# A change to a kernel

A Trainium2 kernel in raw Bass. Each change is traced through the code before it is run; then its result is given, and at the end why.

## The inputs

From the reference program:

~~~python
kernel_name = 'mk_adaln_ffn_d4_seqx_r8_4fa4eb'
~~~

The reference program's inputs, by name, type and shape:

~~~text
x: float32 [64, 32, 512]
cond_128: float32 [64, 128]
fside_S_0: float32 [32]
L0_cond_weight: float32 [32, 8, 9]
L0_cond_c_weight: float32 [32, 128]
L0_ffn_W_org: float32 [512, 512]
L0_ffn_lora_down: float32 [8, 512, 64]
L0_ffn_lora_up: float32 [8, 64, 512]
L0_ffn_lora_keys: float32 [8, 128]
L0_ffn_Wq: float32 [128, 512]
L1_cond_W0: float32 [128, 128]
L1_cond_b0: float32 [128]
L1_cond_W1: float32 [128, 128]
L1_cond_b1: float32 [128]
L1_cond_W2: float32 [128, 8]
L1_cond_b2: float32 [8]
L1_cond_weight: float32 [8, 32, 32, 1]
L1_cond_bias_k: float32 [8, 32]
L1_ffn_A_w: float32 [512, 512]
L1_ffn_B_w: float32 [512, 512]
L1_ffn_Wq_w: float32 [16, 512]
L1_ffn_keys: float32 [64, 16]
L2_cond_weight: float32 [32, 8, 9]
L2_cond_c_weight: float32 [32, 128]
L2_ffn_W: float32 [512, 512]
L2_ffn_b: float32 [512]
L2_ffn_A: float32 [512, 32]
L2_ffn_Bmat: float32 [32, 512]
L2_ffn_LiMEs: float32 [8, 32]
L3_cond_W0: float32 [128, 128]
L3_cond_b0: float32 [128]
L3_cond_W1: float32 [128, 128]
L3_cond_b1: float32 [128]
L3_cond_W2: float32 [128, 8]
L3_cond_b2: float32 [8]
L3_cond_weight: float32 [8, 32, 32, 1]
L3_cond_bias_k: float32 [8, 32]
L3_ffn_W: float32 [512, 512]
L3_ffn_bias: float32 [512]
L3_ffn_A: float32 [16, 16, 512]
L3_ffn_Bf: float32 [16, 512, 16]
L3_ffn_coeffs: float32 [16]
L3_ffn_scales: float32 [16]
~~~

## The kernel

This version passes the check below. Parts that the changes do not touch are left out, as marked.

~~~python
from contextlib import ExitStack
import concourse.bass as bass
from concourse import mybir
ALU = mybir.AluOpType
ACT = mybir.ActivationFunctionType
AX = mybir.AxisListType
F32 = mybir.dt.float32
F32R = mybir.dt.float32r
P = 128
B, S, D = 64, 32, 512
R, M = 4, 128
TB = P // S
NT = B // TB
G = 4
NG = NT // G
GB = G * TB
CG = 4
CO = S // CG
E0 = 8
K1 = 8
E1, RANK1 = 64, 8
Z2, E2 = 32, 8
ZS = 3 * Z2
SLICES = ZS + 2 * E2
EPS = 1e-6
WARM_UP = 8
TAKEN = -3.0e38
def columns(*sizes):
    starts = [0]
    for n in sizes:
        starts.append(starts[-1] + n)
    return starts
# ... lines 33 to 36 left out
def build(nc, t_in, out, scratch, scratch_agg, scratch_bias):
    ctx = ExitStack()
    with ctx:
        def sb(name, shape, dt=F32):
            return ctx.enter_context(nc.sbuf_tensor(name, shape, dt))
        def sem(name):
            return ctx.enter_context(nc.semaphore(name))
        WA_at = -(-nc.sbuf_base // 32) * 32
        WA = [[sb(f"wa{j}_{h}", [P, 4, D], F32R) for h in ("hi", "lo")] for j in range(3)]
        WB_at = -(-nc.sbuf_base // 32) * 32
        WB = [[sb(f"wb{j}_{h}", [P, 4, D], F32R) for h in ("hi", "lo")] for j in range(2)]
# ... lines 48 to 51 left out
        ST = [sb(f"st_{h}", [P, G, D], F32R) for h in ("hi", "lo")]
        def over(name, shape, at, room_at, room, dt=F32):
            size = 4
            for n in shape[1:]:
                size *= n
            assert at + size <= room
            return nc.alloc_sbuf_tensor_at(name, shape, dt, offset=room_at + at)
        def over_wb(name, shape, at):
            return over(name, shape, at, WB_at, 4 * 4 * D * 4)
        def over_st(name, shape, at):
            return over(name, shape, at, ST_at, 2 * G * D * 4)
        def over_up(name, shape, at, dt=F32):
            return over(name, shape, WA_ROOM + at, WA_at, 3 * WA_ROOM // 2, dt)
        KB = 1024
        WA_ROOM = 2 * 2 * 4 * D * 4
# ... lines 67 to 85 left out
        sl_ring = over_up("sl_ring", [SLICES, G * P], 6 * KB)
        lg = over_up("lg", [P, 8, NT, E2], 8 * KB)
        anc = over_up("anc", [P, NT, 2 * E2], 12 * KB)
# ... lines 89 to 91 left out
        F = sb("F", [P, G, D])
        YB = [[sb(f"y{j}_{h}", [P, R, G * P], F32R) for h in ("hi", "lo")] for j in range(2)]
        Y = YB[0]
        xf_at = -(-nc.sbuf_base // 32) * 32
        xf = sb("xf", [P, G, TB, M + 2])
        ZP = over("zp_r", [ZS + 2, G * P], 0, xf_at, G * D * 4, F32R)
        BM = over("bmat_r", [ZS + 2, D], 2 * KB, xf_at, G * D * 4, F32R)
        conv_w = [sb(f"conv{j}", [P, 3, R * CO]) for j in range(2)]
        ctx_w = sb("ctx_w", [P, 2, CG, R * CO])
        fside = sb("fside", [P, CG])
        agg = sb("agg", [P, NT, S])
        sc_p = sb("sc_p", [GB, E0, 64])
        stage = sb("stage", [P, 2, D])
        cst = sb("cst", [P, C_ALL])
        ident = cst[:, C_IDENT:C_IDENT + P]
        ones = sb("ones", [1, P])
        ctx_b = sb("ctx_b", [P, 2, CG, NT])
        bias_t = sb("bias_t", [P, 2, NT])
        kq0 = sb("kq0", [P, R, E0])
        KQ1 = sb("kq1", [P, R, 2 * E1], F32R)
        SLW = [sb(f"slice_{h}", [P, R, SLICES], F32R) for h in ("hi", "lo")]
        bias3 = sb("bias3", [P, D])
        act_table = sb("act_table", [1, 1])
        att_nm = sb("att_nm", [B, 2])
        att_e = sb("att_e", [B, 2, K1])
        att_s = sb("att_s", [B, 2])
        att_r = sb("att_r", [B, 2])
        att = sb("att", [B, 2, K1])
        attT = sb("attT", [K1, 2, B])
        ysum = sb("ysum", [P, R, GB])
        sc_nm = sb("sc_nm", [GB, 1])
        sc_e = sb("sc_e", [GB, E0])
        sc_s = sb("sc_s", [GB, 1])
        sc_r = sb("sc_r", [GB, 1])
        coef = sb("coef", [P, 4, GB])
        top = sb("top", [P, G, 2, 8])
        g_nm = sb("g_nm", [P, G])
        g_s = sb("g_s", [P, G])
        g_r = sb("g_r", [P, G])
        amax = sb("amax", [P, 2])
        amax_all = sb("amax_all", [P, 2])
        ascale = sb("ascale", [P, 2])
        arecip = sb("arecip", [P, 2])
        lgs = sb("lgs", [P, 4, NT])
        e3w = sb("e3w", [P, 2])
        pb = [ctx.enter_context(nc.psum_tensor(f"bank{i}", [P, D], F32)) for i in range(8)]
        NAMES = """cst_in setup_in setup2_in kernels_in conv0_in conv2_in org_in dn_in up_in x_in stage_in w2s_in
            agg_stored agg_in out_done spill_done b3_in
            ones_set border_set kq1_zero conv_w ctx_w ctx_ps ctx_ready xf_in fside_in
            tables_ps kq0_sb kq1_hi kq1_lo delta_slice_sb slice_w_hi slice_w_lo bias3_added gelu_table
            hid_ps hid_sb att_ps att_max att_exp att_inv att_ready attT_ps attT_sb
            bias_ps bias_sb agg_ps agg_sb org_lo raw_hi raw_lo
            y_ps y_f yt_ps mt_ps y_hi y_lo ysum_done
            sc0_ps sc0_max sc0_exp sc0_inv coef_p coef_ps coef_sb h_ps h_f h_hi h_lo ff_ps x_new
            stage_hi stage_lo
            sct_ps sct_sb sc1_ps sc1_sb top_a took_a top_b took_b top_neg gate_exp gate_sum gate_ready
            z_ps zg_f zt_ps zt_hi zt_lo
            sl_ps sl_sb z2_sb anc_ps anc_sb anc_max anc_all anc_eps anc_inv
            lg_step lg_exp lg_sig w_ready wT_ps wT_sb pm_ps zp_ready zp_hi zp_lo ones2_set bm_hi bm_lo bm_m bm_ready delta_ps delta_new
            e3_ready b3_ready w3_ps w3_f w3_hi w3_lo""".split()
        s = {n: sem(n) for n in NAMES}
        block = ctx.enter_context(nc.Block())
        def upto(layer, i, t):
            return G * i + (layer * NT + t + 1)
        def xf_bytes(layer, i):
            return 16 * G * i + 16 * G * (layer // 2 * NG + 1)
        def mix_bank(i):
            return 4 + i if i else 0
        def alone(eng):
            eng.wait_ge(s["cst_in"], 16)
        def x_tile(i, t):
            return x[:, bass.ds(i * G + t, 1), :].rearrange("p a n -> p (a n)")
        def y_of(layer, i):
            return YB[i % 2] if layer >= 2 else Y
        def conv_view(v):
            return v.rearrange("p (b r o) -> p r b o", b=TB, r=R)
        def y_view(v, t):
            return v[:, :, t * P:(t + 1) * P].rearrange("p r (b o) -> p r b o", b=TB)
        @block.sync
        def _(sp):
# ... lines 172 to 189 left out
            def next_xhat(i):
                sp.wait_ge(s["y_ps"], upto(0, i, G - 1))
                for t in range(G):
                    sp.dma_start(xf[:, t, :, 1:M + 1], xh_dram[bass.ds(i * G + (G + t), 1)].rearrange("a p b m -> (a p) b m"))\
                        .then_inc(s["xf_in"], 16)
            def stage1_in(i, first=False):
                if first:
                    sp.wait_ge(s["conv_w"], 2 * CG)
                else:
                    sp.wait_ge(s["stage_lo"], 2 * i)
                for j, w in enumerate((a1_dram, b1_dram)):
                    sp.dma_start(stage[:, j], w[:, bass.ds(i, 1), :].rearrange("p a n -> p (a n)")).then_inc(s["stage_in"], 16)
            next_xhat(0)
            sp.wait_ge(s["agg_sb"], 4)
# ... lines 204 to 216 left out
            with sp.Fori(0, NG - 1) as i:
                sp.wait_ge(s["stage_lo"], i + 2 * NG)
                sp.dma_start(stage[:, 0], w2_dram[:, bass.ds(i, 1), :].rearrange("p a n -> p (a n)")).then_inc(s["w2s_in"], 16)
                for t in range(G):
                    sp.wait_ge(s["x_new"], upto(1, i, t))
                    sp.dma_start(spill[bass.ds(i * G + t, 1)].rearrange("a p n -> (a p) n"), x_tile(i, t)).then_inc(s["spill_done"], 16)
            sp.wait_ge(s["stage_lo"], 3 * NG - 1)
            sp.dma_start(stage[:, 0], w2_dram[:, NG - 1, :]).then_inc(s["w2s_in"], 16)
# ... lines 225 to 236 left out
            sp.dma_start(bmat[:, :], t_in["bmat"]).then_inc(s["b3_in"], 16)
            sp.dma_start(bias3[:, :], t_in["bias3"].broadcast_to((P, D))).then_inc(s["b3_in"], 16)
            sp.wait_ge(s["y_ps"], 2 * NT)
            sp.dma_start(agg[:, :, :], agg_dram[1]).then_inc(s["agg_in"], 16)
# ... lines 241 to 247 left out
            with sp.Fori(0, NG) as i:
                for t in range(G):
                    sp.wait_ge(s["x_new"], upto(3, i, t))
                    sp.dma_start(out_tok[bass.ds(i * G + t, 1)].rearrange("a p n -> (a p) n"), x_tile(i, t)).then_inc(s["out_done"], 16)
            sp.wait_ge(s["out_done"], 16 * NT)
        @block.scalar
        def _(act):
            copy = nc.scalar.activation
            act.dma_start(setup[:, 0:S_WQ0], t_in["setup"][:, 0:S_WQ0]).then_inc(s["setup_in"], 16)
            act.dma_start(cst[:, :], t_in["cst"]).then_inc(s["cst_in"], 16)
            for j in range(CG):
                per_row = t_in["cst"][j * CO:(j + 1) * CO, C_FSIDE:C_FSIDE + 1].unsqueeze(0).broadcast_to((P // CO, CO, 1))
                act.dma_start(fside[:, j:j + 1], per_row, allow_slow_non_contiguous=True).then_inc(s["fside_in"], 16)
            act.wait_ge(s["ones_set"], 1)
            nc.scalar.activation(act_table[:, :], ones[0:1, 0:1], ACT.Gelu).then_inc(s["gelu_table"], 1)
            def conv_y_hi(layer, i, t, at=0):
                act.wait_ge(s["yt_ps"], upto(layer // 2, i, t))
                y_hi = Y[0] if layer == 0 else y_of(layer, i)[0]
                copy(y_view(y_hi, t), conv_view(pb[at + t][:, :]), ACT.Copy).then_inc(s["y_hi"], 1)
            def gelu(k):
                for j in range(2):
                    act.wait_ge(s["hid_ps"], 2 * k + 2)
                    copy(hid[:, j, k, :], pb[6][:, (2 * k + j) * B:(2 * k + j + 1) * B], ACT.Gelu,
                         bias=cst[:, C_MB + 2 * j + k:C_MB + 2 * j + k + 1]).then_inc(s["hid_sb"], 1)
            def raw_hi(j, raw, c):
                copy(WA[j][0][:, c], raw[:, c, :], ACT.Copy).then_inc(s["raw_hi"], 1)
            def exp0(i):
                act.wait_ge(s["sc0_max"], i + 1)
                copy(sc_e[:, :], pb[0][0:GB, 0:E0], ACT.Exp, bias=sc_nm[:, 0:1], accum_out=sc_s[:, 0:1]).then_inc(s["sc0_exp"], 1)
                act.wait_ge(s["coef_ps"], i + 1)
                copy(coef[:, :, :], pb[1][:, 0:4 * GB].rearrange("p (c b) -> p c b", c=4), ACT.Copy).then_inc(s["coef_sb"], 1)
            def h_hi(i):
                for c in range(4):
                    act.wait_ge(s["h_f"], 4 * i + (c + 1))
                    copy(ST[0][:, c], F[:, c], ACT.Copy).then_inc(s["h_hi"], 1)
            def stage_hi(dst, i, slot):
                copy(dst[:, bass.ds(i, 1), :].rearrange("p a n -> p (a n)"), stage[:, slot], ACT.Copy).then_inc(s["stage_hi"], 1)
            def stage1_hi(i):
                act.wait_ge(s["stage_in"], 32 * i + 32)
                stage_hi(a1[0], i, 0)
                stage_hi(b1[0], i, 1)
# ... lines 289 to 329 left out
            def conv_layer(layer, i):
                for t in range(G):
                    conv_y_hi(layer, i, t)
            def slice_copy(i):
                act.wait_ge(s["sl_ps"], i + 1)
                copy(sl_ring[ZS:SLICES, :].rearrange("p (j two) -> p j two", two=2),
                     pb[0][ZS:SLICES, :].rearrange("p (j two) -> p j two", two=2)[:, :, 1:2].broadcast_to((2 * E2, G * P // 2, 2)),
                     ACT.Identity, bias=cst[ZS:SLICES, C_SB:C_SB + 1]).then_inc(s["sl_sb"], 1)
            with act.Fori(1, NG) as i:
                conv_layer(0, i)
# ... lines 340 to 342 left out
            def mix_y(layer, i):
                act.wait_ge(s["bias_sb"], 1)
                for b in range(TB):
                    act.wait_ge(s["y_ps"], upto(layer, i, b))
                    if layer == 1 and i == 0:
                        act.wait_ge(s["h_lo"], 4 * (NG - 1) + b + 1)
                    copy(F[:, b], pb[b][:, :], ACT.Identity, bias=bias_t[:, layer // 2, i * TB + b:i * TB + b + 1])\
                        .then_inc(s["y_f"], 1)
            def mix_y_hi(layer, i):
                for r in range(R):
                    act.wait_ge(s["mt_ps"], upto(layer // 2, i, r))
                    copy(y_of(layer, i)[0][:, r, :], pb[r][:, :], ACT.Copy).then_inc(s["y_hi"], 1)
# ... lines 355 to 386 left out
            def mix_w_sb(i):
                act.wait_ge(s["wT_ps"], i + 1)
                copy(w2T[:, i], pb[mix_bank(i)][0:E2, :], ACT.Copy).then_inc(s["wT_sb"], 1)
            def zp_hi(i):
                if i:
                    act.wait_ge(s["delta_ps"], G * i)
                act.wait_ge(s["zp_ready"], i + 1)
                copy(ZP[0:ZS, :], zp[:, i], ACT.Copy).then_inc(s["zp_hi"], 1)
            def w3_hi(c):
                act.wait_ge(s["w3_f"], c + 1)
                copy(w3[0][:, c], w3_raw[:, c], ACT.Copy).then_inc(s["w3_hi"], 1)
# ... lines 398 to 412 left out
        def _(pool):
            def lo(dst, v, hi):
                return nc.gpsimd.tensor_tensor(dst, v, hi.bitcast(F32), ALU.subtract)
            def raw_lo(j, raw, c):
                pool.wait_ge(s["raw_hi"], 4 * j + c + 1)
                lo(WA[j][1][:, c], raw[:, c, :], WA[j][0][:, c]).then_inc(s["raw_lo"], 1)
            def h_lo(i):
                for c in range(4):
                    pool.wait_ge(s["h_hi"], 4 * i + (c + 1))
                    lo(ST[1][:, c], F[:, c], ST[0][:, c]).then_inc(s["h_lo"], 1)
            def stage_lo(w, i, slot, n):
                pool.wait_ge(s["stage_hi"], n)
                lo(w[1][:, bass.ds(i, 1), :].rearrange("p a n -> p (a n)"), stage[:, slot],
                   w[0][:, bass.ds(i, 1), :].rearrange("p a n -> p (a n)")).then_inc(s["stage_lo"], 1)
            for c in range(4):
                raw_lo(1, raw_dn, c)
# ... lines 429 to 432 left out
                stage_lo(w, 0, j, j + 1)
            with pool.Fori(1, NG) as i:
                h_lo(i)
                for j, w in enumerate((a1, b1)):
                    stage_lo(w, i, j, 2 * i + (j + 1))
            with pool.Fori(0, NG) as i:
                stage_lo(w2, i, 0, i + (2 * NG + 1))
            pool.wait_ge(s["y_ps"], 3 * NT)
            nc.gpsimd.memset(ZP[ZS:ZS + 2, :].bitcast(F32), 1.0).then_inc(s["ones2_set"], 1)
            pool.wait_ge(s["bm_hi"], 1)
            pool.wait_ge(s["ones2_set"], 1)
            lo(BM[2 * Z2:ZS, :], bmat[2 * Z2:ZS, :], BM[2 * Z2:ZS, :]).then_inc(s["bm_lo"], 1)
            pool.wait_ge(s["anc_max"], 2)
            pool.wait_ge(s["bm_lo"], 1)
            nc.gpsimd.partition_all_reduce(amax_all[:, :], amax[:, :], P, bass.bass_isa.ReduceOp.max).then_inc(s["anc_all"], 1)
            def add_bias(i):
                pool.wait_ge(s["y_ps"], upto(3, i, G - 1))
                for t in range(G):
                    nc.gpsimd.tensor_tensor(x_tile(i, t), x_tile(i, t), bias3[:, :], ALU.add).then_inc(s["bias3_added"], 1)
            for c in range(4):
                pool.wait_ge(s["w3_hi"], c + 1)
                lo(w3[1][:, c], w3_raw[:, c], w3[0][:, c]).then_inc(s["w3_lo"], 1)
            pool.wait_ge(s["b3_in"], 80)
            add_bias(0)
            with pool.Fori(1, NG) as i:
                add_bias(i)
        @block.vector
        def _(dve):
            tt, stt, ts = nc.vector.tensor_tensor, nc.vector.scalar_tensor_tensor, nc.vector.tensor_scalar
            nc.vector.memset(ones[:, :], 1.0).then_inc(s["ones_set"], 1)
            nc.vector.memset(KQ1[:, :, :].bitcast(F32), 0.0).then_inc(s["kq1_zero"], 1)
            def conv_w_by_group(k):
                for j in range(CG):
                    rows = slice(32 * j, 32 * j + 32)
                    nc.vector.tensor_copy(conv_w[k][rows, :, :].rearrange("p d (r o) -> p d r o", r=R),
                                          stage[rows, k, 0:3 * P].rearrange("p (d r o) -> p d r o", d=3, r=R)[:, :, :, j * CO:(j + 1) * CO])\
                        .then_inc(s["conv_w"], 1)
            nc.vector.memset(xf[:, :, :, 0:M + 2:M + 1], 0.0).then_inc(s["border_set"], 1)
            def conv_y(layer, i, j):
                dve.wait_ge(s["y_ps"], upto(layer, i, j))
                tt(F[:, j].rearrange("p (t m) -> p t m", t=G), pb[j][:, :].rearrange("p (t m) -> p t m", t=G),
                   ctx_b[:, layer // 2, j, bass.ds(i * G, G)].unsqueeze(2).broadcast_to((P, G, M)),
                   ALU.add).then_inc(s["y_f"], 1)
            def conv_y_lo(layer, i, t, at=0):
                dve.wait_ge(s["y_hi"], upto(layer, i, t))
                y_hi, y_lo = Y if layer == 0 else y_of(layer, i)
                tt(y_view(y_lo, t), conv_view(pb[at + t][:, :]), y_view(y_hi, t).bitcast(F32), ALU.subtract).then_inc(s["y_lo"], 1)
            def sum_rows(t, at=0):
                nc.vector.reduce_sum(ysum[:, :, t * TB:(t + 1) * TB], conv_view(pb[at + t][:, :]), AX.X).then_inc(s["ysum_done"], 1)
            def add_to_x(layer, i, t, scale=None):
                dve.wait_ge(s["ff_ps"], upto(layer, i, t))
                if layer == 3:
                    dve.wait_ge(s["bias3_added"], G * i + (t + 1))
                xt = x_tile(i, t)
                if scale:
                    stt(xt, pb[4 + t][:, :], scale, xt, ALU.mult, ALU.add).then_inc(s["x_new"], 1)
                else:
                    tt(xt, pb[4 + t][:, :], xt, ALU.add).then_inc(s["x_new"], 1)
            def softmax0(i):
                dve.wait_ge(s["sc0_ps"], i + 1)
                nc.vector.reduce_max(sc_nm[:, :], pb[0][0:GB, 0:E0], AX.X, negate=True).then_inc(s["sc0_max"], 1)
                dve.wait_ge(s["sc0_exp"], i + 1)
                nc.vector.reciprocal(sc_r[:, :], sc_s[:, :]).then_inc(s["sc0_inv"], 1)
                dve.wait_ge(s["sc0_inv"], i + 1)
                ts(sc_p[:, :, :], sc_e[:, :].unsqueeze(2).broadcast_to((GB, E0, 64)), sc_r[:, 0:1], None, ALU.mult).then_inc(s["coef_p"], 1)
            def experts0(i):
                dve.wait_ge(s["coef_sb"], i + 1)
                for c in range(4):
                    dve.wait_ge(s["h_ps"], 4 * i + (c + 1))
                    tt(F[:, c].rearrange("p (b o) -> p b o", b=GB), pb[(c + 2) % 4][:, :].rearrange("p (b o) -> p b o", b=GB),
                       coef[:, c, :].unsqueeze(2).broadcast_to((P, GB, S)), ALU.mult).then_inc(s["h_f"], 1)
            def conv0_y_next(i):
                for j in range(CG):
                    dve.wait_ge(s["h_lo"], 4 * i + (j + 1))
                    conv_y(0, i + 1, j)
            def conv_y_split(i, t, at=0):
                conv_y_lo(0, i, t, at)
                sum_rows(t, at)
# ... lines 511 to 518 left out
            tt(ctx_b[:, :, :, :], pb[7][:, 0:2 * B].rearrange("p (k j n) -> p k j n", k=2, j=CG),
               fside[:, :].unsqueeze(1).unsqueeze(3).broadcast_to((P, 2, CG, NT)), ALU.add).then_inc(s["ctx_ready"], 1)
            dve.wait_ge(s["ctx_ready"], 1)
            for j in range(CG):
                conv_y(0, 0, j)
            for c in range(4):
                dve.wait_ge(s["raw_hi"], c + 1)
                tt(worg[1][:, c], raw_org[:, c, :], worg[0][:, c].bitcast(F32), ALU.subtract).then_inc(s["org_lo"], 1)
            dve.wait_ge(s["att_ps"], 1)
            for j in range(2):
# ... lines 529 to 534 left out
            for j in range(2):
                dve.wait_ge(s["att_exp"], j + 1)
                nc.vector.reciprocal(att_r[:, j:j + 1], att_s[:, j:j + 1]).then_inc(s["att_inv"], 1)
            for j in range(2):
                dve.wait_ge(s["att_inv"], j + 1)
                ts(att[:, j, :], att_e[:, j, :], att_r[:, j:j + 1], None, ALU.mult).then_inc(s["att_ready"], 1)
            for t in range(1, G):
                conv_y_split(0, t, at=4)
# ... lines 543 to 547 left out
            conv_w_by_group(1)
            tt(e3w[:, :], cst[:, C_E3:C_E3 + 2], cst[:, C_E3 + 2:C_E3 + 4], ALU.mult).then_inc(s["e3_ready"], 1)
            experts0(0)
            dve.wait_ge(s["x_in"], 16 * NG)
# ... lines 552 to 563 left out
            def mix_y_lo(layer, i):
                y_hi, y_lo = y_of(layer, i)
                for r in range(R):
                    dve.wait_ge(s["y_hi"], upto(layer, i, r))
                    tt(y_lo[:, r, :], pb[r][:, :], y_hi[:, r, :].bitcast(F32), ALU.subtract).then_inc(s["y_lo"], 1)
            add_to_x(0, NG - 1, 0)
            add_to_x(0, NG - 1, 1)
# ... lines 571 to 573 left out
            def layer1(i):
                group_no = i + 1
                tile_no = [G * i + (t + 1) for t in range(G)]
                def zt_lo(t):
                    dve.wait_ge(s["zt_hi"], tile_no[t])
                    tt(ST[1][:, t], pb[t][:, :], ST[0][:, t].bitcast(F32), ALU.subtract).then_inc(s["zt_lo"], 1)
                dve.wait_ge(s["sc1_ps"], group_no)
                nc.vector.reduce_sum(sc1[:, :, :], pb[1][:, :].rearrange("p (t h e) -> p t e h", t=G, h=2), AX.X).then_inc(s["sc1_sb"], 1)
                alone(dve)
                dve.wait_ge(s["sc1_sb"], group_no)
                for t in range(G):
                    nc.vector.max(top[:, t, 0], sc1[:, t]).then_inc(s["top_a"], 1)
                dve.wait_ge(s["top_a"], tile_no[G - 1])
                ts(g_nm[:, :].unsqueeze(2), top[:, :, 0, 0:1], -1.0, None, ALU.mult).then_inc(s["top_neg"], 1)
                for t in range(G):
                    nc.vector.match_replace(g1[:, t], top[:, t, 0], sc1[:, t], TAKEN).then_inc(s["took_a"], 1)
                alone(dve)
                dve.wait_ge(s["took_a"], tile_no[G - 1])
                for t in range(G):
                    nc.vector.max(top[:, t, 1], g1[:, t]).then_inc(s["top_b"], 1)
                alone(dve)
                dve.wait_ge(s["top_b"], tile_no[G - 1])
                for t in range(G):
                    nc.vector.match_replace(g2[:, t], top[:, t, 1], g1[:, t], TAKEN).then_inc(s["took_b"], 1)
                dve.wait_ge(s["took_b"], tile_no[G - 1])
                for t in range(G):
                    dve.wait_ge(s["gate_exp"], tile_no[t])
                    stt(gate[:, t], g2[:, t], TAKEN, ge[:, t], ALU.is_equal, ALU.mult, accum_out=g_s[:, t:t + 1])\
                        .then_inc(s["gate_sum"], 1)
                dve.wait_ge(s["gate_sum"], tile_no[G - 1])
                nc.vector.reciprocal(g_r[:, :], g_s[:, :]).then_inc(s["gate_ready"], 1)
                dve.wait_ge(s["gate_ready"], group_no)
                for t in range(G):
                    if t == G - 1:
                        zt_lo(0)
                    dve.wait_ge(s["z_ps"], tile_no[t])
                    stt(F[:, t].rearrange("p (e r) -> p e r", e=E1), pb[4 + t][:, :].rearrange("p (e r) -> p e r", e=E1),
                        g_r[:, t:t + 1], gate[:, t].unsqueeze(2).broadcast_to((P, E1, RANK1)), ALU.mult, ALU.mult)\
                        .then_inc(s["zg_f"], 1)
                for t in range(1, G):
                    zt_lo(t)
                for t in range(2):
                    add_to_x(1, i, t, scale=2.0)
                if i == NG - 1:
                    for j in range(CG):
                        conv_y(2, 0, j)
                add_to_x(1, i, 2, scale=2.0)
                if i < NG - 1:
                    mix_y_lo(1, i + 1)
                else:
                    for t in range(G):
                        conv_y_lo(2, 0, t)
                add_to_x(1, i, 3, scale=2.0)
            for i in range(NG):
                layer1(i)
            def split_b():
                ts(bmat_t[ZS:ZS + 2, :], BM[ZS:ZS + 2, :].bitcast(F32), cst[ZS:ZS + 2, C_LO:C_LO + 1], None, ALU.mult).then_inc(s["bm_m"], 1)
                dve.wait_ge(s["bm_m"], 1)
                stt(BM[ZS:ZS + 2, :], bmat[ZS:ZS + 2, :], cst[ZS:ZS + 2, C_LO + 1:C_LO + 2], bmat_t[ZS:ZS + 2, :], ALU.mult, ALU.add)\
                    .then_inc(s["bm_ready"], 1)
            def slices(i):
                dve.wait_ge(s["sl_ps"], i + 1)
                ts(z2[:, i * (G * P):(i + 1) * (G * P)], pb[0][0:ZS, :], 1.0, None, ALU.mult).then_inc(s["z2_sb"], 1)
            def anchors(i):
                dve.wait_ge(s["anc_ps"], i + 1)
                nc.vector.tensor_copy(anc[:, i * G:(i + 1) * G, :], pb[1][:, 0:G * 2 * E2].rearrange("p (t e) -> p t e", t=G))\
                    .then_inc(s["anc_sb"], 1)
            def conv2_y(i):
                for j in range(CG):
                    conv_y(2, i, j)
            def conv2_y_lo(i):
                for t in range(G):
                    conv_y_lo(2, i, t)
            add_to_x(2, 0, 0)
            slices(0)
            anchors(0)
            conv2_y(1)
            add_to_x(2, 0, 1)
            conv2_y_lo(1)
            add_to_x(2, 0, 2)
            add_to_x(2, 0, 3)
            slices(1)
            anchors(1)
            conv2_y(2)
            add_to_x(2, 1, 0)
            add_to_x(2, 1, 1)
            conv2_y_lo(2)
            add_to_x(2, 1, 2)
            slices(2)
            anchors(2)
            conv2_y(3)
            add_to_x(2, 1, 3)
            add_to_x(2, 2, 0)
            conv2_y_lo(3)
            add_to_x(2, 2, 1)
            dve.wait_ge(s["b3_in"], 80)
            dve.wait_ge(s["e3_ready"], 1)
            for c in range(2):
                ts(b3_scaled[:, c], b3_raw[:, c], e3w[:, c:c + 1], None, ALU.mult).then_inc(s["b3_ready"], 1)
            slices(3)
            anchors(3)
            dve.wait_ge(s["anc_sb"], NG)
            for h in range(2):
                nc.vector.tensor_reduce(amax[:, h:h + 1], anc[:, :, h * E2:(h + 1) * E2], AX.XY, ALU.max,
                                        apply_absolute_value=True).then_inc(s["anc_max"], 1)
            add_to_x(2, 2, 2)
            add_to_x(2, 2, 3)
            dve.wait_ge(s["anc_all"], 1)
            ts(ascale[:, :], amax_all[:, :], EPS, 2.0, ALU.max, ALU.mult).then_inc(s["anc_eps"], 1)
            dve.wait_ge(s["anc_eps"], 1)
            nc.vector.reciprocal(arecip[:, :], ascale[:, :]).then_inc(s["anc_inv"], 1)
            dve.wait_ge(s["anc_inv"], 1)
            step = [0]
            def then(ins):
                step[0] += 1
                ins.then_inc(s["lg_step"], 1)
                dve.wait_ge(s["lg_step"], step[0])
            def per_tile(v):
                return v.unsqueeze(2).broadcast_to((P, NT, E2))
            then(ts(lg[:, 0], anc[:, :, 0:E2], arecip[:, 0:1], None, ALU.mult))
            then(stt(lg[:, 1], anc[:, :, E2:2 * E2], arecip[:, 1:2], lg[:, 0], ALU.mult, ALU.add))
            then(nc.vector.reduce_max(lgs[:, 0], lg[:, 1], AX.X))
            then(tt(lg[:, 2], lg[:, 1], per_tile(lgs[:, 0]), ALU.subtract))
            add_to_x(2, 3, 0)
            dve.wait_ge(s["lg_exp"], 1)
            then(nc.vector.reduce_sum(lgs[:, 1], lg[:, 3], AX.X))
            then(nc.vector.reciprocal(lgs[:, 2], lgs[:, 1]))
            then(tt(lg[:, 4], lg[:, 3], per_tile(lgs[:, 2]), ALU.mult))
            for n in range(NT):
                last = nc.vector.max(ltop[:, n], lg[:, 4, n])
            last.then_inc(s["w_ready"], 1)
            dve.wait_ge(s["w_ready"], 1)
            then(tt(lg[:, 5], lg[:, 4], ltop[:, :, 1:2].broadcast_to((P, NT, E2)), ALU.subtract))
            add_to_x(2, 3, 1)
            dve.wait_ge(s["lg_sig"], 1)
            then(ts(lg[:, 5], lg[:, 6], 1.0, None, ALU.add))
            then(nc.vector.reciprocal(lg[:, 6], lg[:, 5]))
            then(tt(lg[:, 7], lg[:, 4], lg[:, 6], ALU.mult))
            then(nc.vector.reduce_sum(lgs[:, 1], lg[:, 7], AX.X))
            then(ts(lgs[:, 2], lgs[:, 1], 1e-9, None, ALU.add))
            then(nc.vector.reciprocal(lgs[:, 3], lgs[:, 2]))
            tt(lg[:, 0], lg[:, 7], per_tile(lgs[:, 3]), ALU.mult).then_inc(s["w_ready"], 1)
            def scale_z(i):
                dve.wait_ge(s["pm_ps"], i + 1)
                stt(zp[:, i], pb[mix_bank(i)][0:ZS, :], 0.5, z2[:, i * G * P:(i + 1) * G * P], ALU.mult, ALU.mult).then_inc(s["zp_ready"], 1)
            def zp_lo(i):
                dve.wait_ge(s["zp_hi"], i + 1)
                tt(ZP[Z2:2 * Z2, :], zp[Z2:2 * Z2, i], ZP[Z2:2 * Z2, :].bitcast(F32), ALU.subtract).then_inc(s["zp_lo"], 1)
            def add_delta(i, t):
                dve.wait_ge(s["delta_ps"], G * i + (t + 1))
                xt = x_tile(i, t)
                tt(xt, pb[t][:, :], xt, ALU.add).then_inc(s["delta_new"], 1)
            def w3_sum(c):
                dve.wait_ge(s["w3_ps"], c + 1)
                tt(w3_raw[:, c], pb[4 + c][:, :], w3_raw[:, c], ALU.add).then_inc(s["w3_f"], 1)
            add_to_x(2, 3, 2)
            add_to_x(2, 3, 3)
            w3_sum(0)
            w3_sum(1)
            dve.wait_ge(s["bm_hi"], 1)
            split_b()
            scale_z(0)
            w3_sum(2)
            zp_lo(0)
            add_delta(0, 0)
            w3_sum(3)
            for t in range(1, G):
                add_delta(0, t)
            scale_z(1)
# ... lines 743 to 759 left out
        def _(pe):
            mm = nc.tensor.matmul
            def mm3(out, lh, ll, rh, rl, first, last):
                mm(out, lh, rh, start=first, stop=False, skip_group_check=True)
                mm(out, lh, rl, start=False, stop=False, skip_group_check=True)
                return mm(out, ll, rh, start=False, stop=last, skip_group_check=True)
            def conv(layer, i):
                w = conv_w[layer // 2]
                for d in range(3):
                    for j in range(CG):
                        rows = slice(32 * j, 32 * j + 32)
                        for b in range(TB):
                            last = mm(pb[j][32 * b:32 * b + 32, :].rearrange("p (t m) -> p t m", t=G), w[rows, d, :],
                                      xf[rows, :, b, d:d + M], start=(d == 0), stop=(d == 2), tile_position=(32 * j, 32 * b),
                                      skip_group_check=True)
                        if d == 2:
                            last.then_inc(s["y_ps"], 1)
            def turn(layer, i, t, at=0):
                pe.wait_ge(s["y_f"], upto(layer, i, CG - 1))
                for j in range(CG):
                    last = nc.tensor.transpose(pb[at + t][:, :].rearrange("p (b r j o) -> p j b r o", b=TB, r=R, j=CG)[:, j],
                                               F[:, j, t * M:(t + 1) * M], ident.rearrange("p (b r o) -> p b r o", b=TB, r=R))
                last.then_inc(s["yt_ps"], 1)
            def bank_read(layer, i, t):
                pe.wait_ge(s["x_new"], upto(layer, i, t) - G)
            def from_y(layer, i, t, w, last_group=True, phases=range(R)):
                y_hi, y_lo = Y if layer == 0 else y_of(layer, i)
                if layer % 2 == 0:
# ... lines 788 to 798 left out
            def scores0(i):
                pe.wait_ge(s["ysum_done"], upto(0, i, G - 1))
                for r in range(R):
                    last = mm(pb[0][0:GB, 0:E0], ysum[:, r, :], kq0[:, r, :], start=(r == 0), stop=(r == R - 1), skip_group_check=True)
                last.then_inc(s["sc0_ps"], 1)
            def coefficients0(i):
                for c in range(4):
                    last = nc.tensor.transpose(pb[1][:, c * GB:(c + 1) * GB], sc_p[:, 2 * c:2 * c + 2].rearrange("p e k -> p (e k)"),
                                               cst[0:GB, 0:GB])
                last.then_inc(s["coef_ps"], 1)
            def h0(i):
                for c in range(4):
                    if c == 3:
                        pe.wait_ge(s["coef_sb"], i + 1)
                    for r in range(R):
                        last = mm3(pb[(c + 2) % 4][:, :], lora_dn[0][:, r, c * P:(c + 1) * P], lora_dn[1][:, r, c * P:(c + 1) * P],
                                   Y[0][:, r, :], Y[1][:, r, :], r == 0, r == R - 1)
                    last.then_inc(s["h_ps"], 1)
            def up0_part(i, c, t):
                pe.wait_ge(s["h_hi"], 4 * i + (c + 1))
                pe.wait_ge(s["h_lo"], 4 * i + (c + 1))
                return mm3(pb[4 + t][:, :], ST[0][:, c, t * P:(t + 1) * P], ST[1][:, c, t * P:(t + 1) * P],
                           lora_up[0][:, c, :], lora_up[1][:, c, :], False, c == 3)
            def up0_first(i):
                for c in range(2):
                    for t in range(G):
                        up0_part(i, c, t)
            def up0_last(i, t):
                up0_part(i, 2, t)
                up0_part(i, 3, t).then_inc(s["ff_ps"], 1)
            def up0_and_next(i):
                pe.wait_ge(s["xf_in"], xf_bytes(0, i + 1))
                up0_first(i)
                alone(pe)
                pe.wait_ge(s["h_f"], 4 * i + 4)
                conv(0, i + 1)
                up0_last(i, 0)
                up0_last(i, 1)
                for t in range(G):
                    turn(0, i + 1, t)
                up0_last(i, 2)
                up0_last(i, 3)
# ... lines 841 to 853 left out
            def hidden(k):
                for j in range(2):
                    w = S_MW + (2 * j + k) * P
                    mm(pb[6][:, (2 * k + j) * B:(2 * k + j + 1) * B], setup[:, w:w + P], condT if k == 0 else hid[:, j, 0, :],
                       start=(j == 0), stop=True, skip_group_check=True).then_inc(s["hid_ps"], 1)
            hidden(0)
            def tables(part):
                for r in range(R):
                    if part == 0:
                        last = mm(pb[5][:, r * E0:(r + 1) * E0], setup[:, S_WQ0 + r * M:S_WQ0 + (r + 1) * M], cst[:, C_KEYS0:C_KEYS0 + E0],
                                  start=(r == 0), stop=True, skip_group_check=True)
                    elif part == 1:
                        last = mm(pb[5][:, 32 + r * E2:32 + (r + 1) * E2], setup32[:, T_A2T + r * M:T_A2T + (r + 1) * M],
                                  setup32[:, T_LIMEST:T_LIMEST + E2], start=False, stop=True, skip_group_check=True)
                    else:
                        last = mm(pb[5][:, 64 + r * E1:64 + (r + 1) * E1], setup32[0:16, T_WQ1 + r * M:T_WQ1 + (r + 1) * M],
                                  setup32[0:16, T_KEYS1:T_KEYS1 + E1], start=False, stop=True, skip_group_check=True)
                last.then_inc(s["tables_ps"], 1)
# ... lines 872 to 907 left out
            def mix_kernels(j):
                for h in range(2):
                    mm(pb[2 * j + h][0:B, :], attT[:, j, :], kernels[:, j, h * D:(h + 1) * D], start=True, stop=True)\
                        .then_inc(s["agg_ps"], 1)
# ... lines 912 to 932 left out
            def layer0(i):
                for t in range(G - 1):
                    bank_read(0, i, t)
                    from_y(0, i, t, worg, last_group=False)
                scores0(i)
                bank_read(0, i, G - 1)
                from_y(0, i, 3, worg, last_group=False, phases=range(R - 1))
                pe.wait_ge(s["coef_p"], i + 1)
                from_y(0, i, 3, worg, last_group=False, phases=range(R - 1, R))
                coefficients0(i)
                h0(i)
# ... lines 944 to 947 left out
            def mix(layer, i):
                for b in range(TB):
                    rows = slice(S * b, S * b + S)
                    for t in range(G):
                        last = mm(pb[b][S * t:S * t + S, :], agg[rows, i * G + t, :], x[rows, i * G + t, :], start=True, stop=True,
                                  tile_position=(S * b, S * t), skip_group_check=True)
                    last.then_inc(s["y_ps"], 1)
            def turn_mix(layer, i):
                pe.wait_ge(s["y_f"], upto(layer, i, TB - 1))
                for r in range(R):
                    for b in range(TB):
                        last = nc.tensor.transpose(pb[r][:, :].rearrange("p (t b o) -> p b t o", t=G, b=TB)[:, b],
                                                   F[:, b, r * M:(r + 1) * M], ident.rearrange("p (t o) -> p t o", t=G))
                    last.then_inc(s["mt_ps"], 1)
# ... lines 962 to 971 left out
            def turn_z(i, t):
                pe.wait_ge(s["zg_f"], G * i + (t + 1))
                for c in range(4):
                    last = nc.tensor.transpose(pb[t][:, c * P:(c + 1) * P], F[:, t, c * P:(c + 1) * P], ident)
                last.then_inc(s["zt_ps"], 1)
            pe.wait_ge(s["stage_lo"], 2 * NG)
            def layer1(i):
                bank_read(1, i, 0)
                from_y(1, i, 0, a1).then_inc(s["z_ps"], 1)
                for r in range(R):
                    mm(pb[0][:, :], KQ1[:, r, :], Y[0][:, r, :], start=(r == 0), stop=False, skip_group_check=True)
                    last = mm(pb[0][:, :], KQ1[:, r, :], Y[1][:, r, :], start=False, stop=(r == R - 1), skip_group_check=True)
                last.then_inc(s["sct_ps"], 1)
                bank_read(1, i, 1)
                from_y(1, i, 1, a1, phases=range(2))
                for t in range(G):
                    if t % 2 == 0:
                        pe.wait_ge(s["sct_sb"], 2 * i + (t // 2 + 1))
                    last = nc.tensor.transpose(pb[1][:, t * P:(t + 1) * P], scT[:, t * P:(t + 1) * P], ident)
                last.then_inc(s["sc1_ps"], 1)
                from_y(1, i, 1, a1, phases=range(2, R)).then_inc(s["z_ps"], 1)
                bank_read(1, i, 2)
                from_y(1, i, 2, a1).then_inc(s["z_ps"], 1)
                bank_read(1, i, 3)
                from_y(1, i, 3, a1, phases=range(R - 1))
                turn_z(i, 0)
                from_y(1, i, 3, a1, phases=range(R - 1, R)).then_inc(s["z_ps"], 1)
                turn_z(i, 1)
                turn_z(i, 2)
                for t in range(G):
                    if t == 1:
                        turn_z(i, 3)
                    if t == 2:
                        pe.wait_ge(s["zt_lo"], G * (i + 1))
                        if i < NG - 1:
                            pe.wait_ge(s["x_new"], upto(0, i + 1, G - 1))
                            mix(1, i + 1)
                        else:
                            pe.wait_ge(s["conv_w"], 2 * CG)
                            pe.wait_ge(s["xf_in"], xf_bytes(2, 0))
                            conv(2, 0)
                    if t == 3:
                        if i < NG - 1:
                            turn_mix(1, i + 1)
                        else:
                            turn_group(0)
                    pe.wait_ge(s["zt_hi"], G * i + (t + 1))
                    pe.wait_ge(s["zt_lo"], G * i + (t + 1))
                    for c in range(4):
                        last = mm3(pb[4 + t][:, :], ST[0][:, t, c * P:(c + 1) * P], ST[1][:, t, c * P:(c + 1) * P],
                                   b1[0][:, c, :], b1[1][:, c, :], c == 0, c == 3)
                    last.then_inc(s["ff_ps"], 1)
            def turn_group(i):
                for t in range(G):
                    turn(2, i, t)
# ... lines 1027 to 1030 left out
            def apply_w2(i, t, phases=range(R)):
                bank_read(2, i, t)
                last = from_y(2, i, t, w2, phases=phases)
                if phases[-1] == R - 1:
                    last.then_inc(s["ff_ps"], 1)
            def slices(i):
                y_hi, y_lo = y_of(2, i)
                pe.wait_ge(s["y_hi"], upto(2, i, G - 1))
                pe.wait_ge(s["y_lo"], upto(2, i, G - 1))
                for r in range(R):
                    last = mm3(pb[0][0:SLICES, :], SLW[0][:, r, :], SLW[1][:, r, :], y_hi[:, r, :], y_lo[:, r, :], r == 0, r == R - 1)
                last.then_inc(s["sl_ps"], 1)
            def anchors(i):
                pe.wait_ge(s["sl_sb"], i + 1)
                pe.wait_ge(s["z2_sb"], i + 1)
                for t in range(G):
                    last = nc.tensor.transpose(pb[1][:, t * 2 * E2:(t + 1) * 2 * E2], sl_ring[ZS:SLICES, t * P:(t + 1) * P],
                                               cst[ZS:SLICES, ZS:SLICES])
                last.then_inc(s["anc_ps"], 1)
            def conv2(i):
                pe.wait_ge(s["anc_sb"], i)
                pe.wait_ge(s["xf_in"], xf_bytes(2, i))
                conv(2, i)
# ... lines 1054 to 1074 left out
            apply_w2(1, 3, phases=range(2))
            anchors(2)
            apply_w2(1, 3, phases=range(2, 3))
            conv2(3)
            apply_w2(1, 3, phases=range(3, 4))
            apply_w2(2, 0)
            turn_group(3)
            apply_w2(2, 1)
            apply_w2(2, 2, phases=range(1))
            slices(3)
            apply_w2(2, 2, phases=range(1, 3))
            anchors(3)
            apply_w2(2, 2, phases=range(3, 4))
            apply_w2(2, 3)
            for t in range(G):
                apply_w2(3, t)
            pe.wait_ge(s["b3_ready"], 2)
            def merge_w3(c, k):
                return mm(pb[4 + c][:, :], a3_raw[:, k, c * M:(c + 1) * M], b3_scaled[:, k, :], start=(k == 0), stop=(k == 1))
            for c in range(3):
                pe.wait_ge(s["x_new"], 3 * NT - G + c + 1)
                merge_w3(c, 0)
                merge_w3(c, 1).then_inc(s["w3_ps"], 1)
            pe.wait_ge(s["w_ready"], 2)
            def turn_w(i):
                for t in range(G):
                    last = nc.tensor.transpose(pb[mix_bank(i)][0:E2, t * P:(t + 1) * P], lg[:, 0, G * i + t], ident)
                last.then_inc(s["wT_ps"], 1)
            def mix_limes(i):
                pe.wait_ge(s["wT_sb"], i + 1)
                mm(pb[mix_bank(i)][0:ZS, :], cst[0:E2, C_LIMES:C_LIMES + ZS], w2T[:, i, :], start=True, stop=True).then_inc(s["pm_ps"], 1)
            def deltas(i):
                pe.wait_ge(s["zp_hi"], i + 1)
                pe.wait_ge(s["zp_lo"], i + 1)
                for t in range(G):
                    mm(pb[t][:, :], ZP[:, t * P:(t + 1) * P], BM[:, :], start=True, stop=True).then_inc(s["delta_ps"], 1)
            turn_w(0)
            pe.wait_ge(s["x_new"], 3 * NT)
# ... lines 1113 to 1117 left out
            mix_limes(1)
            pe.wait_ge(s["bm_lo"], 1)
            pe.wait_ge(s["bm_ready"], 1)
            pe.wait_ge(s["ones2_set"], 1)
# ... lines 1122 to 1124 left out
            def apply_w3(i, t, phases=range(R)):
                bank_read(3, i, t)
                last = from_y(3, i, t, w3, phases=phases)
                if phases[-1] == R - 1:
                    last.then_inc(s["ff_ps"], 1)
# ... lines 1130 to 1153 left out
def kernel(**inputs):
# ... lines 1155 to 1157 left out
    def a(name):
        return np.asarray(inputs[name])
    def dec(w):
        return w.reshape(*w.shape[:-1], M, R).swapaxes(-1, -2).reshape(w.shape)
    def chunks(w):
        return w.reshape(w.shape[0] // P, P, -1).swapaxes(0, 1)
    def banded(w):
        per = w.shape[1]
        out = np.zeros((S, R, 3, R, S), np.float32)
        for d in range(3):
            for rp in range(R):
                for r in range(R):
                    k = R * (d - 1) + rp - r + 4
                    if 0 <= k < w.shape[2]:
                        for g in range(S // per):
                            out[g * per:(g + 1) * per, rp, d, r, g * per:(g + 1) * per] = w[g * per:(g + 1) * per, :, k].T
        return out.reshape(P, 3 * P)
    def pack(rows, width, *parts):
        out = np.zeros((rows, width), np.float32)
        for at, v in parts:
            v = v.reshape(v.shape[0], -1)
            out[:v.shape[0], at:at + v.shape[1]] = v
        return out
    w2t = a("L2_ffn_W").T
    w3t = a("L3_ffn_W").T
    def rows_dec(w):
        return w.reshape(M, R, -1)
    two = ("L1", "L3")
    row = np.arange(P)
    cst = pack(P, C_ALL,
               (C_IDENT, np.eye(P)),
               (C_BLK, row[:, None] // S == np.arange(TB)),
               (C_FSIDE, np.tile(a("fside_S_0"), R)[:, None]),
# ... lines 1191 to 1194 left out
               (C_LIMES, np.tile(a("L2_ffn_LiMEs"), (1, 3))),
# ... lines 1196 to 1199 left out
    slices[:, :, 0:ZS] = np.tile(rows_dec(a("L2_ffn_A")), (1, 1, 3))
    slices[:, :, ZS + E2:] = rows_dec(w2t[:, 0:E2])
    setup = pack(P, S_ALL,
                 (S_COND, a("cond_128").T),
                 (S_CTX, np.concatenate([np.tile(a(f"{n}_cond_c_weight").T, (1, R)) for n in ("L0", "L2")], 1)),
# ... lines 1205 to 1235 left out
    t_in = {n: nc.dram_tensor(f"in_{n}", v.shape, mybir.dt.from_np(v.dtype), kind="ExternalInput").ap()
            for n, v in arrays.items()}
    out = nc.dram_tensor("out_x", (B, S, R, M), F32, kind="ExternalOutput").ap()
    scratch = nc.dram_tensor("scratch_x", (B, S, R, M), F32).ap()
    scratch_agg = nc.dram_tensor("scratch_agg", (2, B, S * S), F32).ap()
    scratch_bias = nc.dram_tensor("scratch_bias", (2, B, S), F32).ap()
# ... lines 1242 to 1246 left out
~~~

## The check

Each version is built for the chip and then run in the instruction-level simulator with its race detector on. The run must end, and the outputs must be finite and agree with the reference within bounds. A version can fail by a data race, a semaphore race, a deadlock, NaN or inf, wrong values, a read of memory that it has not written, or a refusal by the build. The simulator fills memory that was never written with NaN and refuses most reads of bytes that still belong to an earlier tile. The race detector takes semaphore waits and drains, with what follows from them, as order. Queue order serves between TensorE's matmuls and transposes, except in the row-tile case below; on another engine it does not order a compute instruction's write after an earlier compute instruction's read, whatever the distance. It also counts as data races, when nothing orders them, two engines on one PSUM bank and 32-partition quadrant, reads included; two matmuls from different row tiles of one tiling mode into one bank and quadrant; and two Pool instructions in which different Q7 cores both read or both write the same 16 partitions, the cores being counted from each operand's start partition. A wait on an engine's compute instruction covers its earlier compute instructions. Most reads of SBUF or PSUM bytes last written under another tensor's name are refused, padding included.

## Change 1, to the kernel above

~~~diff
--- before.py
+++ after.py
@@ -104,7 +104,7 @@
         stage = sb("stage", [P, 2, D])
         cst = sb("cst", [P, C_ALL])
         ident = cst[:, C_IDENT:C_IDENT + P]
-        ones = sb("ones", [1, P])
+        ones = sb("ones", [P, P])
         ctx_b = sb("ctx_b", [P, 2, CG, NT])
         bias_t = sb("bias_t", [P, 2, NT])
         kq0 = sb("kq0", [P, R, E0])
@@ -128,7 +128,8 @@
         g_nm = sb("g_nm", [P, G])
         g_s = sb("g_s", [P, G])
         g_r = sb("g_r", [P, G])
-        amax = sb("amax", [P, 2])
+        sl_top = sb("sl_top", [P, NG])
+        sl_diag = sb("sl_diag", [P, NG * 2 * E2])
         amax_all = sb("amax_all", [P, 2])
         ascale = sb("ascale", [P, 2])
         arecip = sb("arecip", [P, 2])
@@ -146,7 +147,7 @@
             stage_hi stage_lo
             sct_ps sct_sb sc1_ps sc1_sb top_a took_a top_b took_b top_neg gate_exp gate_sum gate_ready
             z_ps zg_f zt_ps zt_hi zt_lo
-            sl_ps sl_sb z2_sb anc_ps anc_sb anc_max anc_all anc_eps anc_inv
+            sl_ps sl_sb z2_sb anc_ps anc_sb sl_top sl_diag max_ps max_all anc_eps anc_inv
             lg_step lg_exp lg_sig w_ready wT_ps wT_sb pm_ps zp_ready zp_hi zp_lo ones2_set bm_hi bm_lo bm_m bm_ready delta_ps delta_new
             e3_ready b3_ready w3_ps w3_f w3_hi w3_lo""".split()
         s = {n: sem(n) for n in NAMES}
@@ -442,9 +443,7 @@
             pool.wait_ge(s["bm_hi"], 1)
             pool.wait_ge(s["ones2_set"], 1)
             lo(BM[2 * Z2:ZS, :], bmat[2 * Z2:ZS, :], BM[2 * Z2:ZS, :]).then_inc(s["bm_lo"], 1)
-            pool.wait_ge(s["anc_max"], 2)
             pool.wait_ge(s["bm_lo"], 1)
-            nc.gpsimd.partition_all_reduce(amax_all[:, :], amax[:, :], P, bass.bass_isa.ReduceOp.max).then_inc(s["anc_all"], 1)
             def add_bias(i):
                 pool.wait_ge(s["y_ps"], upto(3, i, G - 1))
                 for t in range(G):
@@ -626,6 +625,11 @@
                 add_to_x(1, i, 3, scale=2.0)
             for i in range(NG):
                 layer1(i)
+            def spread_max():
+                dve.wait_ge(s["sl_top"], NG)
+                tt(sl_diag[ZS:SLICES, :].rearrange("p (i e) -> p i e", i=NG),
+                   cst[ZS:SLICES, ZS:SLICES].unsqueeze(1).broadcast_to((2 * E2, NG, 2 * E2)),
+                   sl_top[ZS:SLICES, :].unsqueeze(2).broadcast_to((2 * E2, NG, 2 * E2)), ALU.mult).then_inc(s["sl_diag"], 1)
             def split_b():
                 ts(bmat_t[ZS:ZS + 2, :], BM[ZS:ZS + 2, :].bitcast(F32), cst[ZS:ZS + 2, C_LO:C_LO + 1], None, ALU.mult).then_inc(s["bm_m"], 1)
                 dve.wait_ge(s["bm_m"], 1)
@@ -634,6 +638,10 @@
             def slices(i):
                 dve.wait_ge(s["sl_ps"], i + 1)
                 ts(z2[:, i * (G * P):(i + 1) * (G * P)], pb[0][0:ZS, :], 1.0, None, ALU.mult).then_inc(s["z2_sb"], 1)
+            def slice_max(i):
+                dve.wait_ge(s["sl_sb"], i + 1)
+                nc.vector.tensor_reduce(sl_top[ZS:SLICES, i:i + 1], sl_ring[ZS:SLICES, 0:G * P:2], AX.X, ALU.max,
+                                        apply_absolute_value=True).then_inc(s["sl_top"], 1)
             def anchors(i):
                 dve.wait_ge(s["anc_ps"], i + 1)
                 nc.vector.tensor_copy(anc[:, i * G:(i + 1) * G, :], pb[1][:, 0:G * 2 * E2].rearrange("p (t e) -> p t e", t=G))\
@@ -646,6 +654,7 @@
                     conv_y_lo(2, i, t)
             add_to_x(2, 0, 0)
             slices(0)
+            slice_max(0)
             anchors(0)
             conv2_y(1)
             add_to_x(2, 0, 1)
@@ -653,6 +662,7 @@
             add_to_x(2, 0, 2)
             add_to_x(2, 0, 3)
             slices(1)
+            slice_max(1)
             anchors(1)
             conv2_y(2)
             add_to_x(2, 1, 0)
@@ -660,6 +670,7 @@
             conv2_y_lo(2)
             add_to_x(2, 1, 2)
             slices(2)
+            slice_max(2)
             anchors(2)
             conv2_y(3)
             add_to_x(2, 1, 3)
@@ -671,18 +682,18 @@
             for c in range(2):
                 ts(b3_scaled[:, c], b3_raw[:, c], e3w[:, c:c + 1], None, ALU.mult).then_inc(s["b3_ready"], 1)
             slices(3)
+            slice_max(3)
+            spread_max()
             anchors(3)
-            dve.wait_ge(s["anc_sb"], NG)
-            for h in range(2):
-                nc.vector.tensor_reduce(amax[:, h:h + 1], anc[:, :, h * E2:(h + 1) * E2], AX.XY, ALU.max,
-                                        apply_absolute_value=True).then_inc(s["anc_max"], 1)
-            add_to_x(2, 2, 2)
-            add_to_x(2, 2, 3)
-            dve.wait_ge(s["anc_all"], 1)
+            dve.wait_ge(s["max_ps"], 1)
+            nc.vector.tensor_reduce(amax_all[:, :], pb[2][:, 0:NG * 2 * E2].rearrange("p (i h e) -> p h i e", i=NG, h=2), AX.XY, ALU.max)\
+                .then_inc(s["max_all"], 1)
+            dve.wait_ge(s["max_all"], 1)
             ts(ascale[:, :], amax_all[:, :], EPS, 2.0, ALU.max, ALU.mult).then_inc(s["anc_eps"], 1)
             dve.wait_ge(s["anc_eps"], 1)
             nc.vector.reciprocal(arecip[:, :], ascale[:, :]).then_inc(s["anc_inv"], 1)
             dve.wait_ge(s["anc_inv"], 1)
+            dve.wait_ge(s["anc_sb"], NG)
             step = [0]
             def then(ins):
                 step[0] += 1
@@ -694,7 +705,7 @@
             then(stt(lg[:, 1], anc[:, :, E2:2 * E2], arecip[:, 1:2], lg[:, 0], ALU.mult, ALU.add))
             then(nc.vector.reduce_max(lgs[:, 0], lg[:, 1], AX.X))
             then(tt(lg[:, 2], lg[:, 1], per_tile(lgs[:, 0]), ALU.subtract))
-            add_to_x(2, 3, 0)
+            add_to_x(2, 2, 2)
             dve.wait_ge(s["lg_exp"], 1)
             then(nc.vector.reduce_sum(lgs[:, 1], lg[:, 3], AX.X))
             then(nc.vector.reciprocal(lgs[:, 2], lgs[:, 1]))
@@ -704,7 +715,7 @@
             last.then_inc(s["w_ready"], 1)
             dve.wait_ge(s["w_ready"], 1)
             then(tt(lg[:, 5], lg[:, 4], ltop[:, :, 1:2].broadcast_to((P, NT, E2)), ALU.subtract))
-            add_to_x(2, 3, 1)
+            add_to_x(2, 2, 3)
             dve.wait_ge(s["lg_sig"], 1)
             then(ts(lg[:, 5], lg[:, 6], 1.0, None, ALU.add))
             then(nc.vector.reciprocal(lg[:, 6], lg[:, 5]))
@@ -726,8 +737,8 @@
             def w3_sum(c):
                 dve.wait_ge(s["w3_ps"], c + 1)
                 tt(w3_raw[:, c], pb[4 + c][:, :], w3_raw[:, c], ALU.add).then_inc(s["w3_f"], 1)
-            add_to_x(2, 3, 2)
-            add_to_x(2, 3, 3)
+            for t in range(G):
+                add_to_x(2, 3, t)
             w3_sum(0)
             w3_sum(1)
             dve.wait_ge(s["bm_hi"], 1)
@@ -1084,6 +1095,8 @@
             slices(3)
             apply_w2(2, 2, phases=range(1, 3))
             anchors(3)
+            pe.wait_ge(s["sl_diag"], 1)
+            mm(pb[2][:, 0:NG * 2 * E2], ones[ZS:SLICES, :], sl_diag[ZS:SLICES, :], start=True, stop=True).then_inc(s["max_ps"], 1)
             apply_w2(2, 2, phases=range(3, 4))
             apply_w2(2, 3)
             for t in range(G):
~~~

### Trace

1. The hunks in order.
 - `ones` goes from `[1, P]` to `[P, P]`.
 - `amax` goes; `sl_top` `[P, 4]` and `sl_diag` `[P, 64]` arrive.
 - Semaphores `anc_max` and `anc_all` go; `sl_top`, `sl_diag`, `max_ps`, `max_all` arrive.
 - Pool loses the `anc_max` wait and `partition_all_reduce`.
 - Vector gains `spread_max` and `slice_max`, called after each `slices(i)`.
 - The maximum now comes from `pb[2][:, 0:64]` into `amax_all`; the `anc_sb` wait moves below the reciprocal.
 - `add_to_x(2, 2, 2..3)` and `add_to_x(2, 3, 0..3)` move later.
 - TensorE gains a `sl_diag` wait and one matmul into `pb[2]` after `anchors(3)`.

2. Constants and space. `Z2, E2 = 32, 8` gives ZS = 96, SLICES = 112, so the new operands use partitions 96 to 111, starting on a quadrant. `ones` already cost 512 bytes on every partition, since the allocator reserves a narrow tensor's bytes on all 128. The net growth is 16 + 256 − 8 = 264 bytes before padding; the full total cannot be formed with lines left out. Two semaphores more is small against the 256 on the core, of which some are reserved. A tensor and a semaphore sharing a name is already the case with `ctx_w`.

3. Does widening `ones` leave part unwritten? `nc.vector.memset(ones[:, :], 1.0)` now writes all 128 rows. The printed reader is `ones[0:1, 0:1]`, which keeps its shape. A reader in a left-out line that takes `ones[:, :]` as one row would change; no printed line shows one.

4. Does `slice_max(i)` read finished, correctly named bytes? Scalar's `slice_copy` writes `sl_ring[ZS:SLICES, :]` and increments `sl_sb`; `slice_max` waits `sl_sb >= i + 1`, values 1, 2, 3, 4. Only that copy increments it. The source `[:, :, 1:2].broadcast_to(...)` puts each odd column in both places of its pair, so `0:G * P:2` sees all 256 distinct values. The biased values are exactly what the anchors transpose.

5. Can `slice_copy(i + 1)` overwrite `sl_ring` under the read? It waits `sl_ps >= i + 2`. For i = 0, TensorE's `slices(1)` waits `y_lo` of layer 2, group 1; Vector issues `conv2_y_lo(1)` after `slice_max(0)`, and a wait on an engine's compute instruction covers its earlier compute instructions. For i = 1, `conv2_y_lo(2)` follows `slice_max(1)`; for i = 2, `conv2_y_lo(3)` follows `slice_max(2)`. There is no fourth overwrite. The read is ordered each time.

6. `spread_max` waits `sl_top >= 4`, so all four columns are written. Its inputs `cst[96:112, ...]` and `sl_top[96:112, ...]` both start in quadrant 3, so the Vector hang the Trainium skill describes for inputs in different quadrants does not arise. Vector has already waited for `cst_in` through `alone(dve)`. The shapes are 16 × 4 × 16 on all three operands.

7. Is the arithmetic the old maximum? `sl_diag[p, 16i + e] = I[p, e] * top[p, i]`; a column sum with ones gives `top[e, i]` on all 128 partitions. Rearranging `(i h e) -> h i e` with i = 4, h = 2, e = 8 consumes 64 columns, and reducing XY leaves `[P, 2]`: rows 96 to 103, then 104 to 111. The old code reduced `anc[:, :, 0:8]` and `[8:16]` over all tiles and partitions, the same sets. Each sum has one nonzero term, so nothing material is lost. The identity at `cst[ZS:SLICES, ZS:SLICES]` is the one `anchors` already transposes with.

8. The matmul's legality: lhsT is `[16, 128]`, rhs `[16, 64]`, both float32 in SBUF at partition 96; the output is 128 partitions by 64 columns, 256 bytes of one bank. Row start 96 is one of the positions 0/32/64/96, and the anchor transposes use the same start with no explicit tile position.

9. Who else holds bank 2? `conv(2, 3)` and `turn_group(3)` wrote it; Scalar's `conv_y_hi` and Vector's `conv_y` and `conv_y_lo` read it. TensorE's `slices(3)` waits `y_hi` and `y_lo` to `upto(2, 3, 3)`, so all four tiles have been read, hence the row-tile-96 write also cannot overlap those transposes. `apply_w2` writes banks 4 to 7. `merge_w3` for c = 0 to 2 uses 4 to 6 and `turn_w(0)` bank 0.

10. What reuses bank 2 next? Lines 1113 to 1117 are left out, but they follow `pe.wait_ge(s["x_new"], 3 * NT)`. That count comes from `add_to_x(2, 3, 3)`, which Vector issues after the reduce of `pb[2]`. So the reader is finished before any later TensorE write.

11. RAW on TensorE and Vector: TensorE waits `sl_diag >= 1`, which covers the earlier `ones` memset on the same engine. Vector waits `max_ps >= 1` before the reduce, `max_all >= 1` before `ascale`, and `anc_sb >= NG` before `lg[:, 0]` reads `anc`. No new hole appears there.

12. Could the new waits close a cycle? TensorE after `anchors(3)` waits for `spread_max`, which needs `sl_sb = 4`; Vector issues it before its `anchors(3)`, which needs `anc_ps`, already issued. Vector then waits `max_ps`, next on TensorE. Nothing between needs the postponed adds.

13. Do the postponed adds starve TensorE? `bank_read(2, 3, t)` wants `x_new >= upto(2, 2, t)`. For t = 0 and 1 the adds are already done. For t = 2, `add_to_x(2, 2, 2)` follows the fourth `then`; its own `ff_ps` comes from `apply_w2(2, 2, phases=range(3, 4))`, which precedes `apply_w2(3, 2)`. For t = 3, `add_to_x(2, 2, 3)` follows the first `w_ready` and needs Scalar's `lg_exp`. The number of `then` calls is unchanged, so `lg_step` targets still fit. Scalar's lines around `lg_exp` and `lg_sig` are left out; no printed line makes them depend on a postponed add. `merge_w3(c)` needs `add_to_x(2, 3, c)`, now issued after the routing weights, before `w3_sum(0)`. The order of `x_new` increments stays tile by tile.

14. What did the Pool wait protect? Afterwards Pool waits `w3_hi`, which follows Scalar's wait for `w3_f`, which Vector raises later than everything removed. `add_bias` still waits `y_ps` of layer 3. Nothing on Pool writes `amax_all` any more, and Vector is its only writer.

15. Weighing: no fault was found. The riskiest new access is the matmul into `pb[2]`, closed ahead by `pe.wait_ge(s["y_lo"], upto(2, i, G - 1))` with its `y_hi` twin, and behind by the `x_new` wait at 3 * NT. What remains is a left-out use of `ones` and the unseen Scalar order. The forecast is that the version passes.

Verdict before the run: it passes the check (chance of passing: 82 in 100).

### Result

The version passed the check.

## Why change 1 passed

A near version failed with a data race:

~~~text
RaceCondition: Serialization hazard (Pool instruction with Q7 core 0 reading SBUF partitions 64-79 then Pool instruction with Q7 core 4 reading SBUF partitions 64-79): the earlier instruction is Pool instruction #43 and engine Pool is only synchronized with Pool instructions through #42 when the current instruction issues; two Q7 cores both reading, or both writing, the same 16 SBUF partitions at the same time can corrupt data and hang the Pool engine (seen on trn2 hardware). Make the Pool engine wait for the earlier instruction's completion before it issues the current one.
Earlier instruction:
[cut]
~~~

From that version to this one:

~~~diff
--- before.py
+++ after.py
@@ -444,4 +444,5 @@
             pool.wait_ge(s["ones2_set"], 1)
             lo(BM[2 * Z2:ZS, :], bmat[2 * Z2:ZS, :], BM[2 * Z2:ZS, :]).then_inc(s["bm_lo"], 1)
+            pool.wait_ge(s["bm_lo"], 1)
             def add_bias(i):
                 pool.wait_ge(s["y_ps"], upto(3, i, G - 1))
~~~

The place most easily broken is the Pool queue, where `partition_all_reduce` is removed. The earlier instruction there, `lo(BM[2 * Z2:ZS, :], ...)`, has operands on partitions 64 to 95. Cores are counted from the operand's start partition, so Q7 core 0 takes 64-79. The next printed Pool instructions are the `w3` subtractions from partition 0 over all partitions, where core 4 takes 64-79.

The retained `pool.wait_ge(s["bm_lo"], 1)` makes Pool wait for that `lo` before going on. The later wait on `w3_hi` does not replace it. That chain comes through `w3_f` and `w3_ps`, and Vector raises `w3_f` for c = 0 before its own wait on `bm_hi`; no printed line of that chain ahead of it waits for `bm_lo`.

The near version differs by exactly this line. Its message names core 0 and then core 4 reading 64-79, with Pool synchronised only through #42 when #43 is the earlier instruction. Among the printed Pool instructions only this `lo` starts at partition 64, and the wait on it repairs the version, so #43 is this `lo`; the later one is likely `w3` for c = 0, as the pair's source is cut.

The deciding rule, that two Pool instructions whose different cores read the same 16 partitions need a completion wait, comes from the message and the stated check. Before change 1 the same wait stood ahead of `partition_all_reduce`.

On a chip. No chip run of this version is shown, and a pass in the simulator leaves that open.

The trace in hindsight. The outcome was right, but the trace never reached the riskiest place. Step 14 asked what the Pool wait protected and answered with `w3_hi`, `y_ps` and `amax_all`; it did not mention the retained `bm_lo` wait or the Q7 cores. Step 15 put the risk on `pb[2]`, whose ordering does hold.

Step 1 is false in part: "`add_to_x(2, 3, 0..3)` move later". Only t = 0 and 1 move; t = 2 and 3 stay just before `w3_sum(0)`.

Steps 3, 10 and 13 touch left-out lines: other uses of `ones`, the next writer of bank 2, and Scalar's order around `lg_exp`. The pass settles these doubts for the simulator check.

To carry over. When a Pool instruction between two others is removed, check whether the remaining neighbours start at different partitions, so that different Q7 cores both read or both write the same 16 partitions, and find the wait or the explicit drain from which the earlier one's completion follows.
